# A change to a kernel

A Trainium2 kernel in raw Bass. Each change is traced through the code before it is run; then its result is given, and at the end why.

## The inputs

From the reference program:

~~~python
kernel_name = 'mk_gnn_preln_d4_gnn_r8_bb3ce4'
~~~

The reference program's inputs, by name, type and shape:

~~~text
x: float32 [6250, 64]
src: int32 [206250]
dst: int32 [206250]
edge_type_8: int32 [206250]
edge_weight: float32 [206250]
L0_gnn_W: float32 [64, 64]
L0_gnn_att_src: float32 [4, 16]
L0_gnn_att_dst: float32 [4, 16]
L0_gnn_bias: float32 [64]
L0_gnn_gamma: float32 [64]
L0_gnn_beta: float32 [64]
L1_gnn_weight: float32 [64, 64]
L1_gnn_bias: float32 [64]
L2_gnn_W: float32 [64, 64]
L2_gnn_b: float32 [64]
L3_gnn_basis1: float32 [4, 64, 64]
L3_gnn_comp1: float32 [8, 4]
L3_gnn_root1: float32 [64, 64]
L3_gnn_bias1: float32 [64]
L3_gnn_basis2: float32 [4, 64, 64]
L3_gnn_comp2: float32 [8, 4]
L3_gnn_root2: float32 [64, 64]
L3_gnn_bias2: float32 [64]
~~~

## The kernel

This version passes the check below. Parts that the changes do not touch are left out, as marked.

~~~python
import concourse.bass as bass
from concourse import mybir
from contextlib import ExitStack
NODES = 6250
EDGES = 206250
DIM = 64
HEADS = 4
CH = DIM // HEADS
RELS = 8
BASES = 4
SLOPE = 0.2
EPS = 1e-5
P = 128
WINDOWS = -(-NODES // P)
# ... lines 15 to 17 left out
LASTW = WINDOWS - 1
# ... lines 19 to 21 left out
CHUNKS = WINDOWS // CHUNK
assert CHUNK * CHUNKS == WINDOWS
HALVES = (slice(0, 4 * CHUNK), slice(4 * CHUNK, WINDOWS))
PARTS = 3
WIDE = DIM + 2 * HEADS
TW = 3 * WIDE
BIG = 1e30
RANGE = 80.0
# ... lines 30 to 43 stand in the diff
STOP = 4
def ring_before(j, ring):
    if j >= ring:
        return True, j - ring
    return False, max(i for i in range(NJ) if i % ring == j % ring)
def is_zero(dx):
    return isinstance(dx, int) and dx == 0
def gnn_stack(nc, x, src, dst, etype, eweight, w0, att_src, att_dst, bias0, gamma0, beta0, w1t, b1, w2t, b2,
# ... lines 52 to 57 left out
    codes = nc.dram_tensor("codes", (WINDOWS, 2, CPW, P), bf16, kind="Internal").ap()
    ctx = ExitStack()
    with ctx:
        def sb(name, shape, dt=f32):
            return ctx.enter_context(nc.sbuf_tensor(name, shape, dt))
        def sem(name):
            return ctx.enter_context(nc.semaphore(name))
# ... lines 65 to 68 left out
        tmp = sb("tmp", [P, WINDOWS, DIM])
        Hp = sb("Hp", [P, WINDOWS, TW], bf16)
# ... lines 71 to 91 left out
        onesb = sb("onesb", [P, P], bf16)
        before_b = sb("before_b", [P, P], bf16)
        own_b = sb("own_b", [P, P], bf16)
        rest_b = sb("rest_b", [P, P], bf16)
        iota_i = sb("iota_i", [P, 3 * P], i32)
        iota = sb("iota", [P, 3 * P])
        iotab = sb("iotab", [P, 2 * P], bf16)
# ... lines 99 to 123 left out
        ps = [PS[:, b * 512:(b + 1) * 512] for b in range(8)]
        psb = [b.bitcast(bf16) for b in ps]
        class Carve:
            def __init__(self, at=0):
                self.at = at
            def take(self, n, dt=f32):
                size = n * (2 if dt is bf16 else 4)
                size = -(-size // 32) * 32
                a = self.at
                self.at += size
                assert self.at <= ARENA, self.at
                v = arena[:, a // 4:(a + size) // 4]
                if dt is not f32:
                    v = v.bitcast(dt)
                return v[:, 0:n]
        at_first = agg[:, :, :].rearrange("p w c -> p (w c)")
        basis = at_first[:, 0:2 * BASES * DIM].rearrange("p (n b o) -> p n b o", n=2, b=BASES)
        comp = at_first[:, 512:512 + 2 * RELS * BASES].rearrange("p (n r b) -> p n r b", n=2, r=RELS)
        att = at_first[:, 640:640 + 2 * DIM].rearrange("p (n c) -> p n c", n=2)
        attw = at_first[:, 768:768 + 2 * DIM].rearrange("p (n c) -> p n c", n=2)
        Wall = at_first[:, 896:896 + WCOLS]
        Wrest = at_first[:, 896 + WCOLS:896 + WCOLS + (WCOLS - WSTART[3])]
# ... lines 146 to 149 left out
        hT_first = ewB[:, 0:HTN // 2].bitcast(bf16).rearrange("p (a w b n) -> p a w b n", a=2, w=CHUNK, b=2)
        hT_later = arena[:, 0:HTN // 2].bitcast(bf16).rearrange("p (a w b n) -> p a w b n", a=2, w=CHUNK, b=2)
        cv = Carve()
        ECOLS = COLS + NJ
        gkey, w2 = cv.take(ECOLS), cv.take(ECOLS)
        tg32 = cv.take(ECOLS, bf16)
        rec_at = cv.at
# ... lines 157 to 171 stand in the diff
        cdS = cv.take(3 * CPW, bf16).rearrange("p (t c) -> p t c", t=3)
        cb = cv.take(CPW, bf16)
        tcode = cv.take(2 * P, bf16)
        rc = Carve(raw_at)
        srcI, dstI, typI = (rc.take(COLS, i32) for _ in range(3))
        rc = Carve(rec_at)
        dstB_i, dstB = rc.take(COLS, i32), rc.take(COLS)
# ... lines 179 to 183 left out
        fs, fe, fz = (rc.take(4 * WINDOWS)[0:32].rearrange("p (t w) -> p t w", t=4) for _ in range(3))
        f1, f2, f3, f4 = (rc.take(WINDOWS)[0:32] for _ in range(4))
        cnt_junk = rc.take(WINDOWS * CPW, bf16)
        cv = Carve()
        BC = [cv.take(2 * GS[0] * P, bf16) for _ in range(3)]
        OT = [cv.take(2 * GS[0] * P, bf16) for _ in range(3)]
        OD = [cv.take(GS[0] * P, bf16).rearrange("p (k n) -> p k n", n=P) for _ in range(3)]
        W3W = PARTS * (DIM + HEADS)
        W3 = [cv.take(GS[0] * W3W, bf16).rearrange("p (k c) -> p k c", c=W3W) for _ in range(2)]
        WV = DIM + HEADS
        Wf = [cv.take(GS[0] * WV).rearrange("p (k c) -> p k c", c=WV) for _ in range(2)]
        Rf = [cv.take(GS[0] * WV).rearrange("p (k c) -> p k c", c=WV) for _ in range(2)]
        mx = [cv.take(GS[0] * HEADS).rearrange("p (k c) -> p k c", c=HEADS) for _ in range(2)]
# ... lines 197 to 203 left out
        cv = Carve()
        CD = [cv.take(GS[0] * P, bf16).rearrange("p (k n) -> p k n", n=P) for _ in range(3)]
        CS = [cv.take(GS[0] * P, bf16).rearrange("p (k n) -> p k n", n=P) for _ in range(3)]
        AB = [cv.take(GS[0] * P, bf16) for _ in range(3)]
# ... lines 208 to 214 left out
        cv = Carve()
        rBC = [cv.take(GS[0] * P, bf16) for _ in range(3)]
        rOT = [cv.take(GS[0] * P, bf16) for _ in range(3)]
        RO = [cv.take(GS[0] * 2 * P, bf16).rearrange("p (k n) -> p k n", n=2 * P) for _ in range(2)]
        RW = PARTS * DIM
        RG = [cv.take(GS[0] * RW, bf16).rearrange("p (k c) -> p k c", c=RW) for _ in range(2)]
# ... lines 221 to 229 left out
        cv = Carve(2 * HTN)
        qsrc, qdst, qtyp, qew, qrel = (cv.take(COLS) for _ in range(5))
# ... lines 232 to 240 left out
        late_at = cv.at
# ... lines 242 to 248 left out
        qI = [rc.take(COLS, i32) for _ in range(2)]
        s_load, s_edges, s_x, s_xtail = sem("s_load"), sem("s_edges"), sem("s_x"), sem("s_xtail")
        s_dstrow = sem("s_dstrow")
        s_wts, s_wts3, s_wr = sem("s_wts"), sem("s_wts3"), sem("s_wr")
        s_const, s_pool, s_dve = sem("s_const"), sem("s_pool"), sem("s_dve")
        s_var, s_std, s_centered, s_squared = sem("s_var"), sem("s_std"), sem("s_centered"), sem("s_squared")
        s_h, s_h1, s_hrest, s_h2, s_hparts = sem("s_h"), sem("s_h1"), sem("s_hrest"), sem("s_h2"), sem("s_hparts")
        s_w, s_hT, s_hTc, s_y, s_yc = sem("s_w"), sem("s_hT"), sem("s_hTc"), sem("s_y"), sem("s_yc")
        s_stat, s_statT, s_statD, s_statA, s_runs = (sem(n) for n in (
            "s_stat", "s_statT", "s_statD", "s_statA", "s_runs"))
# ... lines 259 to 265 stand in the diff
        k_fl, k_flp, k_oc, k_mi = sem("k_fl"), sem("k_flp"), sem("k_oc"), sem("k_mi")
        f_bc = [sem(f"f_bc{a}") for a in range(3)]
        f_oht, f_ohd, f_gath, f_whole, f_high, f_rest, f_mid, f_low = (sem(n) for n in (
            "f_oht", "f_ohd", "f_gath", "f_whole", "f_high", "f_rest", "f_mid", "f_low"))
        f_mx, f_exp, f_scat, f_sum, f_accout, f_ohm, f_step = (sem(n) for n in (
            "f_mx", "f_exp", "f_scat", "f_sum", "f_accout", "f_ohm", "f_step"))
        f_mg, f_mstep, f_mmx, f_mexp, f_misc = (sem(n) for n in ("f_mg", "f_mstep", "f_mmx", "f_mexp", "f_misc"))
        r_oht, r_oh, r_gath, r_ev, r_scat, r_sum = (sem(n) for n in (
            "r_oht", "r_oh", "r_gath", "r_ev", "r_scat", "r_sum"))
        z_free, z_s, z_hi, z_rest, z_mid, z_low, z_t, z_tc, z_out, z_done = (sem(n) for n in (
            "z_free", "z_s", "z_hi", "z_rest", "z_mid", "z_low", "z_t", "z_tc", "z_out", "z_done"))
        q_load, q_idx, q_in, q_mm, q_ei, q_eo = (sem(n) for n in ("q_load", "q_idx", "q_in", "q_mm", "q_ei", "q_eo"))
        q_gath = [[sem(f"q{n}_gath{s}") for s in range(STOP)] for n in range(6)]
        q_zp, q_zt, q_zc, q_zo = sem("q_zp"), sem("q_zt"), sem("q_zc"), sem("q_zo")
# ... lines 280 to 290 left out
        def _(sp):
# ... lines 292 to 295 left out
            sp.dma_start(dstB_i, dst[0:1, :].to_broadcast((P, COLS))).then_inc(s_dstrow, 16)
# ... lines 297 to 300 left out
            for n, v in enumerate((bias0, gamma0, beta0, b1, b2, bias1, bias2)):
                sp.dma_start(rows[:, n, :], v.rearrange("(a c) -> a c", a=1).to_broadcast((P, DIM))).then_inc(s_wts3, 16)
            for n, (b, c, rt) in enumerate(((basis1, comp1, root1), (basis2, comp2, root2))):
# ... lines 304 to 306 left out
                sp.dma_start(comp[:, n, :, :].rearrange("p r b -> p (r b)"),
                             c.rearrange("r b -> (r b)").rearrange("(a c) -> a c", a=1)
                             .to_broadcast((P, RELS * BASES))).then_inc(s_wts3, 16)
            with sp.Fori(0, WINDOWS) as d:
# ... lines 311 to 318 left out
            with sp.If(runs > 1):
                for to, of in ((qrel.bitcast(i32), src), (qI[0], dst), (qI[1], etype), (qew, eweight)):
                    sp.dma_start(to, of).then_inc(q_load, 16)
            sp.wait_ge(s_t0, 2)
            sp.dma_start(td.rearrange("(w p) c -> p w c", p=P), dtab[:, :, :]).then_inc(s_table, 16)
            def load_codes(order, both, at):
                sp.wait_ge(s_begin, at + 1)
                with sp.Fori(0, WINDOWS) as d:
                    for g in range(NG):
# ... lines 328 to 331 left out
                        of = codes[bass.ds(d, 1), 0:2 if both else 1, G0[g]:G0[g] + GS[g], :]
                        m = (2 if both else 1) * GS[g] * P
                        sp.dma_start(to[:, 0:m].rearrange("p (t c) -> p t c", t=2 if both else 1),
                                     of.rearrange("o t k n -> o t (k n)")
                                     .to_broadcast((P, 2 if both else 1, GS[g] * P))).then_inc(f_bc[g % 3], 16)
# ... lines 337 to 351 left out
        def _(pool):
# ... lines 353 to 356 left out
            pool.memset(onesb[:, :], 1.0).then_inc(s_const, 1)
# ... lines 358 to 366 left out
            for n in range(2):
                for b in range(BASES):
                    of_base = basis[:, n, b, :][:, None, :].to_broadcast((P, RELS, DIM))
                    of_relation = comp[:, n, :, b][:, :, None].to_broadcast((P, RELS, DIM))
# ... lines 371 to 380 left out
            at = [None, 0]
            def plink(ins, hold=False):
                at[1] += 1
                ins.then_inc(k_pool, 1)
                pool.wait_ge(k_pool, at[0] + at[1])
                if hold:
                    pool.sem_inc(s_held, 1)
            def places(dx, first):
                at[0], at[1] = (0 if first else dx * (PA + PC) - PC), 0
                c = pool.value_load(c0i[0:1, bass.ds(dx, 1)], min_val=0, max_val=COLS - 1)
                plink(pool.tensor_tensor(w2c, w2[:, bass.ds(c, NJ)], pbase[:, 0:1].to_broadcast((P, NJ)), ALU.add))
                plink(pool.tensor_copy(tgc, tg32[:, bass.ds(c, NJ)]), True)
                plink(pool.tensor_scalar(isd, w2c, pbase[:, 1:2], None, ALU.is_equal))
                pool.wait_ge(k_rank, dx * NJ + NJ + 4)
                pool.sem_inc(s_held, 1)
                plink(pool.tensor_copy(rk, rank))
                pool.sem_inc(k_free, 1)
                plink(pool.tensor_scalar(gd, rk, 32.0, None, ALU.is_ge))
                plink(pool.tensor_tensor(gd, gd, isd, ALU.mult), True)
                plink(pool.tensor_scalar(t37, gd, -32.0, None, ALU.mult))
# ... lines 401 to 409 stand in the diff
                pool.wait_ge(k_perm, dx * NJ + NJ)
                plink(pool.tensor_tensor(E[:, :, EW:EW + 1].rearrange("p j c -> p (j c)"), ovb, w2c, ALU.mult))
                plink(pool.tensor_tensor(E[:, :, EW + 1:EW + 2].rearrange("p j c -> p (j c)"), ovb, tgc, ALU.mult))
                plink(pool.tensor_tensor(pbase[:, :], pbase[:, :], pstep[:, :], ALU.add))
                pool.wait_ge(k_oe, dx + 1)
                pool.sem_inc(s_held, 1)
                plink(pool.tensor_scalar(u37, oe, 32.0, 200.0, ALU.is_ge, ALU.mult))
# ... lines 417 to 426 stand in the diff
                at[0], at[1] = base, 0
                pool.wait_ge(k_code, dx + 1)
                pool.sem_inc(s_held, 1)
                plink(pool.tensor_scalar(cb, cdS[:, 1, :], float(P), -float(P), ALU.is_gt, ALU.mult))
                plink(pool.tensor_tensor(cdS[:, 2, :], cdS[:, 1, :], cb, ALU.add))
                plink(pool.tensor_copy(cdA3[:, bass.ds(dx, 1), :].rearrange("p w c -> p (w c)"), cdS[:, 2, :]))
                pool.sem_inc(k_cd, 1)
                assert at[1] == PC
            pool.wait_ge(s_keys, 1)
            places(0, True)
            with pool.Fori(1, WINDOWS) as d:
# ... lines 438 to 442 left out
            def gather_all(n, table, width, by, tables, both=False):
                pool.wait_ge(s_table, 16 * tables)
                with pool.Fori(0, WINDOWS) as w:
                    with pool.Fori(0, COLS // STOP) as i:
# ... lines 447 to 468 left out
            def split_few(of, rest, to, v, hi, mid, lo):
                mlink(pool.tensor_copy(to[:, :, hi:hi + v], of))
                mlink(pool.tensor_tensor(rest, of, to[:, :, hi:hi + v], ALU.subtract))
# ... lines 472 to 474 left out
            def lowest(order, dx, g, v):
                n = dx * NG + g
                sz = GS[g]
                pool.wait_ge(f_mid, order * NN + n + 1)
                pool.tensor_tensor(W3[g % 2][:, 0:sz, 2 * v:3 * v], Rf[g % 2][:, 0:sz, 0:v],
                                   W3[g % 2][:, 0:sz, v:2 * v], ALU.subtract).then_inc(f_low, 1)
            def few_bc(a, n):
                return a[:, :, None].to_broadcast((P, MC, n))
# ... lines 483 to 486 left out
            with pool.Else():
# ... lines 488 to 490 left out
                for g in range(NG):
# ... lines 492 to 496 left out
                    if g == 4:
                        pool.wait_ge(f_mexp, 1)
                        for h in range(HEADS):
                            mlink(pool.tensor_tensor(
                                Wm[:, :, h * CH:(h + 1) * CH], Gm[:, :, h * CH:(h + 1) * CH],
                                Wm[:, :, DIM + h:DIM + h + 1].to_broadcast((P, MC, CH)), ALU.mult))
                        split_few(Wm, Gm[:, :, 0:WV], W3m, WV, 0, WV, 2 * WV)
                with pool.Fori(1, WINDOWS) as d:
# ... lines 505 to 519 left out
            with pool.Else():
# ... lines 521 to 528 left out
                with pool.Fori(1, WINDOWS) as d:
                    for g in range(NG):
                        lowest(1, d, g, DIM)
            for n in (3, 4):
# ... lines 533 to 536 left out
                with pool.Else():
# ... lines 538 to 540 left out
                    with pool.Fori(0, WINDOWS) as d:
# ... lines 542 to 545 left out
        def _(act):
            for n, v in enumerate((att_src, att_dst)):
                act.dma_start(att[:, n, :], v.rearrange("h c -> (h c)").rearrange("(a c) -> a c", a=1)
                              .to_broadcast((P, DIM))).then_inc(s_wts, 16)
# ... lines 550 to 552 left out
            def squares_and_roots(n):
                for h, ws in enumerate(HALVES):
                    act.wait_ge(s_centered, 2 * n + h + 1)
                    act.activation(Y[:, ws, 0:DIM], tmp[:, ws, :], ACT.Square).then_inc(s_squared, 1)
# ... lines 557 to 560 left out
            def parts_of_h(n):
                for h, ws in enumerate(HALVES):
                    act.wait_ge(s_h, 2 * n + h + 1)
                    act.activation(Hp[:, ws, DIM:2 * DIM], Hn[:, ws, :], ACT.Copy).then_inc(s_h1, 1)
                for h, ws in enumerate(HALVES):
                    act.wait_ge(s_hrest, 2 * n + h + 1)
                    act.activation(Hp[:, ws, 2 * DIM:3 * DIM], tmp[:, ws, :], ACT.Copy).then_inc(s_h2, 1)
# ... lines 568 to 582 left out
            act.sem_inc(k_rank, 4)
            act.sem_inc(k_tdma, 16)
            act.sem_inc(k_tcode, 1)
            def rank_column(dx, j):
                act.wait_ge(k_pref, dx * NJ + j + 1)
                act.activation(junk[:, j % 4, :], ps[j % 4][:, 0:KEYS], ACT.Relu, bias=m256[:, 0:1],
                               accum_out=rank[:, j:j + 1]).then_inc(k_rank, 1)
            def evict_codes(dx):
                act.wait_ge(k_perm, dx * NJ + 2 * NJ)
                act.wait_ge(k_tr, dx + 1)
                by_field = ps[4][:, 0:EW].rearrange("p (f c) -> p f c", f=REC)
# ... lines 594 to 596 left out
                act.activation(m0[:, bass.ds(dx, 1), 0:REC].rearrange("p w f -> p (w f)"),
                               by_field[0:32, :, CPW], ACT.Copy)
                act.activation(m0[:, bass.ds(dx, 1), REC:REC + 2].rearrange("p w f -> p (w f)"),
                               ps[4][0:32, EW:EW + 2], ACT.Copy).then_inc(k_code, 1)
# ... lines 601 to 603 left out
                act.activation(tcode[0:CPW, :], psb[5][0:CPW, 0:2 * P], ACT.Copy).then_inc(k_tcode, 1)
            for j in range(NJ):
                rank_column(0, j)
            def sort_body(dx, first, last):
                for j in range(NJ):
                    if not last:
                        if j == 0:
                            act.wait_ge(k_free, dx + 1)
# ... lines 612 to 618 stand in the diff
                sort_body(d, False, False)
            sort_body(LASTW, False, True)
            evict_codes(LASTW)
            evict_turned(LASTW)
            act.wait_ge(s_runs, 1)
            runs = act.value_load(runs_i[0:1, 0:1], min_val=1, max_val=2)
            def highest(order, dx, g, v):
# ... lines 626 to 639 left out
            with act.If(runs > 1):
                with act.Fori(0, WINDOWS) as w:
                    with act.Fori(0, COLS) as i:
                        act.wait_ge(q_ei, w * COLS + i + 1)
                        act.activation(qx[:, 0:HEADS], qx[:, 8:8 + HEADS], ACT.Exp).then_inc(q_eo, 1)
            with act.Else():
                exponents(0, 0)
                def attend(dx, first, last):
                    for g in range(NG):
# ... lines 649 to 652 left out
                        elif not last:
                            exponents(dx + 1, 0)
                        if first and g == 3:
# ... lines 656 to 658 left out
                with act.Fori(1, LASTW) as d:
# ... lines 660 to 665 left out
            with act.If(runs < 2):
                with act.Fori(0, WINDOWS) as d:
# ... lines 668 to 680 left out
            with act.If(runs < 2):
                with act.Fori(0, WINDOWS) as d:
# ... lines 683 to 689 left out
            for n in (3, 4):
                o = n - 3
                act.wait_ge(s_begin, n + 1)
                with act.If(runs < 2):
# ... lines 694 to 701 left out
                    def high_of_sums(dx):
                        act.wait_ge(z_s, dx + (o * WINDOWS + 1))
                        act.activation(Zp[:, RELS, :], Hp[:, bass.ds(dx, 1), 0:RW].rearrange("p w c -> p (w c)"), ACT.Copy)
# ... lines 705 to 713 left out
                    def relate(dx, first, last):
                        for g in range(NG):
                            if g < NG - 1:
                                gathered(dx, g + 1)
                            elif not last:
                                gathered(dx + 1, 0)
                            if not first:
# ... lines 721 to 731 left out
                    with act.Fori(1, LASTW) as d:
# ... lines 733 to 741 left out
        def _(pe):
            def turn(n):
                width = (WIDE, DIM, DIM)[n]
                hT = hT_first if n == 0 else hT_later
                def flips(c):
# ... lines 747 to 750 left out
                    for j in range(CHUNK):
                        for b in range(2):
                            to = (2 * (j % 4) + b) * P
                            last = pe.transpose(psb[j // 4 + 2 * (v % 2)][:, to:to + P],
                                                Hp[:, c * CHUNK + j, (1 - b) * DIM:(3 - b) * DIM], identb[:, :])
# ... lines 756 to 771 left out
            pe.wait_ge(s_const, 8)
            turn(0)
            pe.wait_ge(s_c0, 1)
            pe.transpose(ps[4][0:2, 0:P], c0f[:, :], ident[:, :]).then_inc(s_c0T, 1)
            pe.wait_ge(s_stat, 1)
            pe.transpose(ps[5][0:9, 0:P], stat[:, :], ident[:, :]).then_inc(s_statT, 1)
            pe.sem_inc(k_perm, NJ)
# ... lines 779 to 800 stand in the diff
                pe.matmul(ps[6][:, 0:NJ], before_b[:, :], ovb, start=True, stop=True)
                pe.matmul(ps[6][:, NJ:2 * NJ], onesb[:, :], ovb, start=True, stop=True).then_inc(k_ovp, 1)
            def turn_codes(dx):
                pe.wait_ge(k_cd, dx + 1)
                pe.wait_ge(k_tcode, dx + 1)
                pe.sem_inc(s_held, 1)
# ... lines 807 to 820 stand in the diff
            sort_body(0, True, False)
            with pe.Fori(1, LASTW) as d:
                sort_body(d, False, False)
            sort_body(LASTW, False, True)
            turn_codes(LASTW)
            pe.wait_ge(k_fl, 1)
            pe.matmul(ps[0][0:32, 0:4 * WINDOWS], before_b[0:32, 0:32], fl.rearrange("p t w -> p (t w)"),
                      start=True, stop=True)
            pe.matmul(ps[1][0:32, 0:4 * WINDOWS], onesb[0:32, 0:32], fl.rearrange("p t w -> p (t w)"),
# ... lines 830 to 843 left out
            def add_all(n, v):
                with pe.Fori(0, WINDOWS) as w:
                    with pe.Fori(0, COLS) as i:
# ... lines 847 to 866 left out
            with pe.If(runs > 1):
                with pe.Fori(0, WINDOWS) as w:
                    with pe.Fori(0, COLS) as i:
# ... lines 870 to 875 left out
            def gather(order, dx, g, attends):
                n = dx * NG + g
                v = WIDE if attends else DIM
                sz = GS[g]
                pe.wait_ge(f_oht, n + (order * NN + 4))
                pe.wait_ge(f_whole, n + (2 * order * NN + 1))
                for k in range(sz):
                    c = G0[g] + k
                    to = bank_at(g, k)
                    for a in range(PARTS):
                        if c < WINDOWS:
                            rhs = Hp[:, c, a * v:(a + 1) * v]
                        else:
                            rhs = Hp[:, bass.ds(dx, 1), a * v:(a + 1) * v].rearrange("p w c -> p (w c)")
                        last = pe.matmul(to[:, 0:v], OT[g % 3][:, k * P:(k + 1) * P], rhs, start=(a == 0),
                                         stop=(a == PARTS - 1 and not attends))
                    if attends:
                        for a in range(PARTS):
                            last = pe.matmul(to[:, DIM:WIDE], OT[g % 3][:, (sz + k) * P:(sz + k + 1) * P],
# ... lines 895 to 914 left out
            def edge_pass(order, v, used, attends):
                def body(dx, last):
                    for g in range(NG):
                        if g < NG - 2:
                            gather(order, dx, g + 2, attends)
                        elif not last:
# ... lines 921 to 924 left out
                with pe.Fori(0, LASTW) as d:
# ... lines 926 to 1074 left out
        def _(dve):
# ... lines 1076 to 1080 left out
            def bc(a, n):
                return a[:, :, None].to_broadcast((*a.shape, n)) if len(a.shape) == 2 else \
                    a[:, :, :, None].to_broadcast((*a.shape, n))
# ... lines 1084 to 1089 left out
            def center(v):
                n = norms[0]
                norms[0] += 1
                for ws in HALVES:
                    link(dve.tensor_reduce(st[:, 0, ws], v[:, ws, :], AX.X, ALU.add))
                    link(dve.tensor_scalar(st[:, 0, ws], st[:, 0, ws], 1.0 / DIM, None, ALU.mult))
                    dve.tensor_tensor(tmp[:, ws, :], v[:, ws, :], bch(st[:, 0, ws]), ALU.subtract).then_inc(s_centered, 1)
# ... lines 1097 to 1114 left out
            def norm_relu(v):
                center(v)
                for ws in HALVES:
                    dve.scalar_tensor_tensor(out=Hn[:, ws, :], in0=tmp[:, ws, :], scalar=0.0, in1=bch(st[:, 2, ws]),
# ... lines 1119 to 1149 left out
            link(dve.tensor_copy(iotab[:, :], iota_i[:, 0:2 * P]))
            link(dve.tensor_scalar(iotab1[:, :], iotab[:, :], 1.0, None, ALU.add))
# ... lines 1152 to 1159 left out
            link(dve.scalar_tensor_tensor(out=own_b[:, :], in0=ident[:, :], scalar=256.0, in1=before_b[:, :],
                                          op0=ALU.mult, op1=ALU.add))
            link(dve.tensor_scalar(rest_b[:, :], own_b[:, :], -1.0, 1.0, ALU.mult, ALU.add))
# ... lines 1163 to 1193 left out
            key, win = gkey[:, 0:COLS], w2[:, 0:COLS]
# ... lines 1195 to 1213 left out
            dve.memset(gkey[:, COLS:], PADKEY)
            dve.memset(w2[:, COLS:], PADKEY)
            dve.memset(tg32[:, COLS:], 0.0)
            dve.memset(rec3[:, COLS:, :], 0.0)
            dve.tensor_scalar(rec3[:, 0:COLS, 1], dr, 1.0, None, ALU.add)
            dve.tensor_scalar(rec3[:, 0:COLS, 0], sr, 1.0, None, ALU.add)
            link(dve.tensor_copy(rec3[:, 0:COLS, 2], ewraw))
            link(dve.tensor_tensor(ewraw, ewraw, rec3[:, 0:COLS, 2], ALU.subtract))
            link(dve.tensor_copy(rec3[:, 0:COLS, 3], ewraw))
            link(dve.tensor_tensor(rec3[:, 0:COLS, 4], ewraw, rec3[:, 0:COLS, 3], ALU.subtract))
            dve.memset(kbase, 0.0)
            dve.memset(zero37, 0.0)
            dve.memset(pbase[:, 0:2], 0.0)
            dve.memset(pbase[:, 2:4], float(WINDOWS))
# ... lines 1228 to 1304 stand in the diff
            for t in range(4):
                dve.tensor_scalar(fs[:, t, :], m0[:, :, 6], 32.0 * t, None, ALU.is_equal)
            link(dve.tensor_scalar(f1, m0[:, :, 1], 0.0, None, ALU.is_gt))
            link(dve.tensor_tensor(fl, fs, f1[:, None, :].to_broadcast((32, 4, WINDOWS)), ALU.mult))
            dve.sem_inc(k_fl, 1)
            link(dve.memset(fz, 0.0))
            dve.wait_ge(k_flp, 1)
# ... lines 1312 to 1328 left out
            for w in range(WINDOWS):
                last = dve.tensor_scalar(OC[:, w, :], iota[0:32, :], f3[:, w:w + 1], None, ALU.is_equal)
# ... lines 1331 to 1348 left out
            for to, of in ((mrel, m_dst), (msrel, m_src)):
                link(dve.tensor_tensor(m_t, of, m_far, ALU.add))
                link(dve.tensor_tensor(to[:, :, :], m_t[:, None, :].to_broadcast((P, WINDOWS, MC)),
                                       bc(winrow[:, :], MC), ALU.subtract))
            link(dve.tensor_tensor(mtyp8[:, :, :], iota[:, 0:8][:, None, :].to_broadcast((P, MC, 8)), bc(m_typ, 8),
                                   ALU.is_equal))
# ... lines 1355 to 1369 left out
            link(dve.tensor_copy(amax[:, :, :], stA[:, 0:4][:, None, :].to_broadcast((P, WINDOWS, HEADS))))
# ... lines 1371 to 1380 left out
            def highest_scores():
# ... lines 1382 to 1387 left out
                four = ident[:, None, :].to_broadcast((P, HEADS, P))
# ... lines 1389 to 1391 left out
                with dve.Fori(0, WINDOWS) as w:
                    with dve.Fori(0, COLS // STOP) as i:
                        for s in range(STOP):
                            count = index_column(0, w, i, s)
                            dve.tensor_scalar(qSf, iota[:, 0:P], qrel[:, bass.ds(i * STOP + s, 1)], None, ALU.is_equal)
# ... lines 1397 to 1399 left out
                            dve.tensor_tensor(qDg, four, bc(qG[:, DIM:DIM + HEADS], P), ALU.mult)
# ... lines 1401 to 1411 left out
            def every_edge(n, kind, v):
                dve.tensor_copy(qrel, qsrc if kind == "count" else qdst)
                settle()
                with dve.Fori(0, WINDOWS) as w:
# ... lines 1416 to 1522 left out
            def flink(ins):
                at[1] += 1
                ins.then_inc(f_step, 1)
                dve.wait_ge(f_step, at[0] + at[1])
            def turned_one_hots(dx, g, order, both, one_hot, of):
# ... lines 1528 to 1537 left out
                dve.tensor_scalar(one_hot[g % 3][:, 0:m], of[g % 3][:, 0:m], pidx[:, 1:2], None,
                                  ALU.is_equal).then_inc(made, 1)
            def edge_pass(order, ofs, v, h_links, attends):
# ... lines 1541 to 1577 left out
                def rest(dx, g):
                    n = dx * NG + (order * NN + g)
                    sz = GS[g]
# ... lines 1581 to 1758 left out
            def relation_pass(o, ofs):
# ... lines 1760 to 1769 left out
                def take_sums(dx):
# ... lines 1771 to 1778 left out
                    dve.tensor_tensor(Zs, Zs, bc(per, DIM), ALU.mult).then_inc(z_s, 1)
# ... lines 1780 to 1829 left out
            for n in (3, 4):
# ... lines 1831 to 1839 left out
                if n == 3:
                    dve.wait_ge(s_table, 16 * 5)
                    link(dve.tensor_tensor(tmp[:, :, :], wide, along(5), ALU.add))
                    for ws in HALVES:
                        dve.tensor_scalar(Hn[:, ws, :], tmp[:, ws, :], 0.0, None, ALU.max).then_inc(s_h, 1)
# ... lines 1845 to 1880 left out
~~~

## The check

Each version is built for the chip and then run in the instruction-level simulator with its race detector on. The run must end, and the outputs must be finite and agree with the reference within bounds. A version can fail by a data race, a semaphore race, a deadlock, NaN or inf, wrong values, a read of memory that it has not written, or a refusal by the build. The simulator fills memory that was never written with NaN and refuses most reads of bytes that still belong to an earlier tile.

## Change 1, to the kernel above

~~~diff
--- before.py
+++ after.py
@@ -30,14 +30,16 @@
 NJ = 37
 KEYS = 4 * WINDOWS
 CPW = WINDOWS + 1
-COLV = WINDOWS + 2
+COLV = WINDOWS + 3
 GS = (10, 8, 8, 8, 8, 8)
 G0 = (0, 10, 18, 26, 34, 42)
 NG = len(GS)
 assert sum(GS) == CPW
 MC = 3
-CRING = 8
-LAG = 12
+LAG = 24
+BATCHES = ((0, 8), (8, 16), (16, 24), (24, 32), (32, NJ))
+NB = len(BATCHES)
+NA = NJ - 2
 REC = 5
 EW = REC * COLV
 PADKEY = -1.0e6
@@ -157,15 +159,19 @@
         rec = cv.take(ECOLS * REC, bf16)
         rec3 = rec.rearrange("p (j f) -> p j f", f=REC)
         raw_at = cv.at
-        E = cv.take(NJ * (EW + 3), bf16).rearrange("p (j c) -> p j c", j=NJ)
+        E = cv.take(NJ * (EW + 4), bf16).rearrange("p (j c) -> p j c", j=NJ)
         cv.at = max(cv.at, raw_at + 3 * 6464)
         small_at = cv.at
-        cum = cv.take(CRING * KEYS, bf16).rearrange("p (r k) -> p r k", r=CRING)
-        OS = cv.take(CRING * P, bf16).rearrange("p (r k) -> p r k", r=CRING)
+        OK = Hp[:, :, :].rearrange("p w c -> p (w c)")[:, 0:NJ * KEYS].rearrange("p (j k) -> p j k", k=KEYS)
+        CU = at_first[:, 0:(NJ - 1) * KEYS // 2].bitcast(bf16).rearrange("p (j k) -> p j k", k=KEYS)
+        OS = tmp[:, :, :].rearrange("p w c -> p (w c)")[:, 0:NJ * P // 2].bitcast(bf16).rearrange(
+            "p (j n) -> p j n", n=P)
+        OCOL = cv.take(NJ * COLV, bf16).rearrange("p (j c) -> p j c", c=COLV)
         junk = cv.take(4 * KEYS, bf16).rearrange("p (r k) -> p r k", r=4)
-        keym, rank, rk, w2c, isd, gd, t37, r2, colv, slot, oe, oscan, zero37, u37 = (cv.take(NJ) for _ in range(14))
+        keym4, colv4, slot4 = (cv.take(NJ * 4, bf16).rearrange("p (j t) -> p j t", t=4) for _ in range(3))
+        rank, rk, w2c, isd, gd, t37, r2, colv, slot, oe, oscan, zero37, u37 = (cv.take(NJ) for _ in range(13))
         tgc, ovb = cv.take(NJ, bf16), cv.take(NJ, bf16)
-        recc = cv.take(NJ * REC, bf16).rearrange("p (j f) -> p j f", f=REC)
+        rec4 = cv.take(NJ * REC * 4, bf16).rearrange("p (j f t) -> p j f t", f=REC, t=4)
         kbase = cv.take(1)
         pbase = cv.take(4)
         pstep = cv.take(4)
@@ -259,7 +265,8 @@
         s_c0, s_c0T, s_keys = sem("s_c0"), sem("s_c0T"), sem("s_keys")
         s_self, s_pself, s_t0, s_th = sem("s_self"), sem("s_pself"), sem("s_t0"), sem("s_th")
         s_held, s_table, s_begin, s_out = sem("s_held"), sem("s_table"), sem("s_begin"), sem("s_out")
-        k_step, k_cum, k_pref, k_rank, k_free = (sem(n) for n in ("k_step", "k_cum", "k_pref", "k_rank", "k_free"))
+        k_step, k_oh, k_cum, k_pref, k_rank, k_free = (sem(n) for n in (
+            "k_step", "k_oh", "k_cum", "k_pref", "k_rank", "k_free"))
         k_pool, k_ov, k_ovp, k_oe, k_slot = (sem(n) for n in ("k_pool", "k_ov", "k_ovp", "k_oe", "k_slot"))
         k_exp, k_perm, k_code, k_ew, k_cd = (sem(n) for n in ("k_exp", "k_perm", "k_code", "k_ew", "k_cd"))
         k_tr, k_tcode, k_tdma = sem("k_tr"), sem("k_tcode"), sem("k_tdma")
@@ -401,9 +408,9 @@
                 plink(pool.tensor_tensor(r2, rk, t37, ALU.add), True)
                 plink(pool.tensor_scalar(ovb, r2, 32.0, None, ALU.is_ge))
                 pool.sem_inc(k_ov, 1)
-                pool.wait_ge(k_exp, dx * NJ + NJ)
+                pool.wait_ge(k_exp, dx * NB + NB)
                 pool.sem_inc(s_held, 1)
-                plink(pool.tensor_copy(recc, rec3[:, bass.ds(c, NJ), :]), True)
+                plink(pool.tensor_copy(rec4, rec3[:, bass.ds(c, NJ), :][:, :, :, None].to_broadcast((P, NJ, REC, 4))), True)
                 plink(pool.tensor_scalar(colv, gd, pbase[:, 2:3], None, ALU.mult))
                 plink(pool.tensor_tensor(colv, colv, w2c, ALU.add))
                 plink(pool.tensor_tensor(slot, r2, tgc, ALU.add))
@@ -417,10 +424,12 @@
                 plink(pool.tensor_tensor(u37, u37, oe, ALU.add))
                 plink(pool.tensor_tensor(u37, u37, slot, ALU.subtract))
                 plink(pool.tensor_tensor(u37, u37, ovb, ALU.mult))
-                plink(pool.tensor_tensor(slot, slot, u37, ALU.add), True)
+                plink(pool.tensor_tensor(slot4, slot[:, :, None].to_broadcast((P, NJ, 4)),
+                                         u37[:, :, None].to_broadcast((P, NJ, 4)), ALU.add), True)
                 plink(pool.tensor_scalar(u37, colv, -1.0, float(CPW), ALU.mult, ALU.add))
                 plink(pool.tensor_tensor(u37, u37, ovb, ALU.mult))
-                plink(pool.tensor_tensor(colv, colv, u37, ALU.add))
+                plink(pool.tensor_tensor(colv4, colv[:, :, None].to_broadcast((P, NJ, 4)),
+                                         u37[:, :, None].to_broadcast((P, NJ, 4)), ALU.add))
                 pool.sem_inc(k_slot, 1)
                 assert at[1] == PA
             def untyped_codes(dx, base):
@@ -612,7 +621,7 @@
                         rank_column(dx + 1, j)
                     if j == 1 and not first:
                         evict_codes(dx - 1)
-                    if j == 28 and not first:
+                    if j == 34 and not first:
                         evict_turned(dx - 1)
             sort_body(0, True, False)
             with act.Fori(1, LASTW) as d:
@@ -779,22 +788,23 @@
             pe.sem_inc(k_tr, 1)
             pe.wait_ge(s_keys, 1)
             def prefix(dx, j, first):
-                pe.wait_ge(k_cum, dx * NJ + j + 1)
+                if j % 8 == 0:
+                    pe.wait_ge(k_oh, dx * NB + j // 8 + 1)
+                if j > 1:
+                    pe.wait_ge(k_cum, dx * NA + j - 1)
                 here, i = ring_before(j, 4)
                 if here or not first:
                     pe.wait_ge(k_rank, dx * NJ + (i + 5 if here else i + 5 - NJ))
                 to = ps[j % 4][:, 0:KEYS]
-                if j == 0:
-                    last = pe.matmul(to, own_b[:, :], cum[:, 0, :], start=True, stop=True)
-                else:
-                    pe.matmul(to, own_b[:, :], cum[:, j % CRING, :], start=True, stop=False)
-                    last = pe.matmul(to, rest_b[:, :], cum[:, (j - 1) % CRING, :], start=False, stop=True)
-                last.then_inc(k_pref, 1)
+                if j > 0:
+                    pe.matmul(to, onesb[:, :], (OK if j == 1 else CU)[:, j - 1, :], start=True, stop=False)
+                pe.matmul(to, own_b[:, :], OK[:, j, :], start=(j == 0), stop=True).then_inc(k_pref, 1)
             def permute(dx, j):
-                pe.wait_ge(k_exp, dx * NJ + j + 1 + NJ)
+                if j % 8 == 0:
+                    pe.wait_ge(k_exp, dx * NB + j // 8 + 1 + NB)
                 if j == 0 and not is_zero(dx):
                     pe.wait_ge(k_ew, dx)
-                pe.matmul(ps[4][:, 0:EW + 2], OS[:, j % CRING, :], E[:, j, 0:EW + 2],
+                pe.matmul(ps[4][:, 0:EW + 2], OS[:, j, :], E[:, j, 0:EW + 2],
                           start=(j == 0), stop=(j == NJ - 1)).then_inc(k_perm, 1)
             def overflow(dx):
                 pe.wait_ge(k_ov, dx + 1)
@@ -807,14 +817,15 @@
                 pe.transpose(psb[5][0:CPW, 0:P], cdS[:, 0, :], identb[:, :])
                 pe.transpose(psb[5][0:CPW, P:2 * P], cdS[:, 2, :], identb[:, :]).then_inc(k_tr, 1)
             def sort_body(dx, first, last):
-                for t in range(NJ + LAG):
-                    if t < NJ and not last:
+                for t in range(NJ):
+                    if not last:
                         prefix(dx + 1, t, False)
-                    if t == 3:
+                    if t == 10:
                         overflow(dx)
                     if t >= LAG:
-                        permute(dx, t - LAG)
-                    if t == 22 and not first:
+                        for j in range(3 * (t - LAG), min(3 * (t - LAG) + 3, NJ)):
+                            permute(dx, j)
+                    if t == 33 and not first:
                         turn_codes(dx - 1)
             for j in range(NJ):
                 prefix(0, j, True)
@@ -1228,77 +1239,103 @@
             dve.memset(pstep[:, 0:1], -1000.0)
             dve.memset(pstep[:, 1:2], 1.0)
             link(dve.memset(pstep[:, 2:4], -1.0))
-            dve.sem_inc(k_exp, NJ)
+            dve.sem_inc(k_exp, NB)
             dve.sem_inc(s_keys, 1)
             at = [None, 0]
             def klink(ins):
                 at[1] += 1
                 ins.then_inc(k_step, 1)
                 dve.wait_ge(k_step, at[0] + at[1])
+            def fours(of):
+                return bc(of, 4)
+            def compare(to, iota_of, codes4):
+                sz, n = to.shape[1], to.shape[2]
+                return dve.tensor_tensor(to.rearrange("p k (n t) -> p k n t", t=4),
+                                         iota_of[:, 0:n].rearrange("p (n t) -> p n t", t=4)[:, None, :, :]
+                                         .to_broadcast((P, sz, n // 4, 4)),
+                                         codes4[:, :, None, :].to_broadcast((P, sz, n // 4, 4)), ALU.is_equal)
             def keys_of(dx):
                 c = dve.value_load(c0i[0:1, bass.ds(dx, 1)], min_val=0, max_val=COLS - 1)
                 if not is_zero(dx):
-                    dve.wait_ge(k_cum, dx * NJ)
-                klink(dve.tensor_scalar(keym, gkey[:, bass.ds(c, NJ)], kbase[:, 0:1], None, ALU.add))
+                    dve.wait_ge(k_oh, dx * NB)
+                klink(dve.tensor_scalar(keym4, fours(gkey[:, bass.ds(c, NJ)]), kbase[:, 0:1], None, ALU.add))
                 klink(dve.tensor_scalar(kbase, kbase, -256.0, None, ALU.add))
-            def cumulate(dx, j, first):
-                here, i = ring_before(j, CRING)
-                if here:
-                    dve.wait_ge(k_pref, dx * NJ + i + 2)
-                elif not first:
-                    dve.wait_ge(k_pref, dx * NJ + (min(i + 2, NJ) - NJ))
-                if j == 0:
-                    dve.tensor_scalar(cum[:, 0, :], iotab[:, 0:KEYS], keym[:, 0:1], None, ALU.is_equal).then_inc(k_cum, 1)
-                else:
-                    dve.wait_ge(k_cum, dx * NJ + j)
-                    dve.scalar_tensor_tensor(out=cum[:, j % CRING, :], in0=iotab[:, 0:KEYS], scalar=keym[:, j:j + 1],
-                                             in1=cum[:, (j - 1) % CRING, :], op0=ALU.is_equal,
-                                             op1=ALU.add).then_inc(k_cum, 1)
+            def key_hots(dx, b):
+                a, z = BATCHES[b]
+                if not is_zero(dx):
+                    dve.wait_ge(k_pref, dx * NJ + (min(z + 1, NJ) - NJ))
+                compare(OK[:, a:z, :], iotab, keym4[:, a:z, :]).then_inc(k_oh, 1)
             def overflow(dx):
                 dve.wait_ge(k_ovp, dx + 1)
                 klink(dve.tensor_tensor_scan(oscan, ps[6][:, NJ:2 * NJ], zero37, 0.0, ALU.add, ALU.add))
                 klink(dve.tensor_tensor(oe, oscan, ps[6][:, 0:NJ], ALU.add))
                 klink(dve.tensor_tensor(oe, oe, ps[6][:, NJ:2 * NJ], ALU.subtract))
                 dve.sem_inc(k_oe, 1)
-            def expand(dx, j):
-                if j == 0:
-                    dve.wait_ge(k_slot, dx + 1)
-                here, i = ring_before(j, CRING)
-                dve.wait_ge(k_perm, dx * NJ + (i + 1 + NJ if here else i + 1))
-                dve.scalar_tensor_tensor(out=E[:, j, 0:EW].rearrange("p (f c) -> p f c", f=REC),
-                                         in0=iotab[:, 0:COLV][:, None, :].to_broadcast((P, REC, COLV)),
-                                         scalar=colv[:, j:j + 1],
-                                         in1=recc[:, j, :][:, :, None].to_broadcast((P, REC, COLV)),
-                                         op0=ALU.is_equal, op1=ALU.mult)
-                dve.tensor_scalar(OS[:, j % CRING, :], iotab[:, 0:P], slot[:, j:j + 1], None,
-                                  ALU.is_equal).then_inc(k_exp, 1)
+            def columns_hot(dx):
+                dve.wait_ge(k_slot, dx + 1)
+                dve.wait_ge(k_exp, dx * NB + NB)
+                klink(compare(OCOL, iotab, colv4))
+            def cumulate(dx, j):
+                if j == 1 or j % 8 == 0:
+                    dve.wait_ge(k_oh, dx * NB + j // 8 + 1)
+                if j > 1:
+                    dve.wait_ge(k_cum, dx * NA + j - 1)
+                dve.tensor_tensor(CU[:, j, :], OK[:, j, :], (OK if j == 1 else CU)[:, j - 1, :],
+                                  ALU.add).then_inc(k_cum, 1)
+            def fields(a, z):
+                to = (P, z - a, REC, COLV // 4, 4)
+                dve.tensor_tensor(E[:, a:z, 0:EW].rearrange("p j (f n t) -> p j f n t", f=REC, t=4),
+                                  OCOL[:, a:z, :].rearrange("p j (n t) -> p j n t", t=4)[:, :, None, :, :].to_broadcast(to),
+                                  rec4[:, a:z, :, :][:, :, :, None, :].to_broadcast(to), ALU.mult)
+            def expand(dx, b, keys):
+                a, z = BATCHES[b]
+                if b == 0:
+                    dve.wait_ge(k_perm, dx * NJ + NJ)
+                if keys:
+                    key_hots(dx + 2, b)
+                j = max(a, 1)
+                for c in range(a, z, 2):
+                    e = min(c + 2, z)
+                    fields(c, e)
+                    if keys and j < min(z, NJ - 1):
+                        cumulate(dx + 2, j)
+                        j += 1
+                    last = compare(OS[:, c:e, :], iotab, slot4[:, c:e, :])
+                    if e == z:
+                        last.then_inc(k_exp, 1)
+                    if keys and j < min(z, NJ - 1):
+                        cumulate(dx + 2, j)
+                        j += 1
+                if keys and j < min(z, NJ - 1):
+                    cumulate(dx + 2, j)
             def evict_weights(dx):
                 dve.wait_ge(k_code, dx + 1)
                 by_field = ps[4][:, 2 * COLV:EW].rearrange("p (f c) -> p c f", f=3)[:, 0:CPW, :]
                 dve.tensor_reduce(ewB[:, bass.ds(dx * CPW, CPW)], by_field, AX.X, ALU.add).then_inc(k_ew, 1)
-            def sort_body(dx, first, last):
-                for t in range(NJ + LAG):
-                    if t < NJ and not last:
-                        if t == 0:
-                            keys_of(dx + 1)
-                        cumulate(dx + 1, t, False)
-                    if t == 3:
-                        overflow(dx)
-                    if t == 6 and not first:
-                        evict_weights(dx - 1)
-                    if t >= LAG:
-                        expand(dx, t - LAG)
+            def sort_body(dx, first, keys):
+                overflow(dx)
+                if not first:
+                    evict_weights(dx - 1)
+                if keys:
+                    keys_of(dx + 2)
+                columns_hot(dx)
+                for b in range(NB):
+                    expand(dx, b, keys)
             at[0], at[1] = 0, 0
-            keys_of(0)
-            for j in range(NJ):
-                cumulate(0, j, True)
-            at[0], at[1] = 2, 0
-            sort_body(0, True, False)
-            with dve.Fori(1, LASTW) as d:
-                at[0], at[1] = d * 5 + 2, 0
-                sort_body(d, False, False)
-            at[0], at[1] = LASTW * 5 + 2, 0
-            sort_body(LASTW, False, True)
+            for d in range(2):
+                keys_of(d)
+                for b in range(NB):
+                    key_hots(d, b)
+                    for j in range(max(BATCHES[b][0], 1), min(BATCHES[b][1], NJ - 1)):
+                        cumulate(d, j)
+            at[0], at[1] = 4, 0
+            sort_body(0, True, True)
+            with dve.Fori(1, LASTW - 1) as d:
+                at[0], at[1] = d * 6 + 4, 0
+                sort_body(d, False, True)
+            at[0], at[1] = (LASTW - 1) * 6 + 4, 0
+            sort_body(LASTW - 1, False, False)
+            sort_body(LASTW, False, False)
             evict_weights(LASTW)
             dve.wait_ge(k_code, WINDOWS)
             link(dve.tensor_copy(m0[:, :, 7], iota[0:32, 0:WINDOWS]))
~~~

### Trace

1. The hunks, in order.
 - Constants: COLV 51 to 52, EW 255 to 260, CRING dropped, LAG 24, BATCHES of 8, 8, 8, 8 and 5 columns, NB = 5, NA = 35.
 - Arena: E is wider; cum and the ring OS go. OK lies in Hp, CU in at_first (agg), OS in tmp. New: OCOL, keym4, colv4, slot4, rec4.
 - Semaphores: k_oh is new.
 - Pool: k_exp is counted in NB; rec4, slot4 and colv4 are written four-fold.
 - ACT: evict_turned moves to j == 34.
 - PE: prefix uses onesb on CU plus own_b on OK. permute waits per batch, three permutes per step from t = 24; overflow at t = 10, turn_codes at t = 33.
 - DVE: batched one-hots, cumulate, fields, expand; keys run two windows ahead.

2. Sizes. WINDOWS = 49, KEYS = 196. OK takes 37*196 = 7252 bf16 of Hp's 49*216 = 10584. OS takes 2368 floats of tmp's 3136. CU takes 36*98 = 3528 floats of agg, whose declaration is left out. In the arena, old cum, OS, 14 vectors and recc are 3136+2048+2240+384 = 7808 bytes. New OCOL, three four-fold tiles, 13 vectors and rec4 are 3872+960+2080+1504 = 8416. E's end moves from raw_at+19392 to raw_at+19536. Growth is 752 bytes; ARENA is left out, so no total can be formed.

3. Is the PSUM output still within a bank? permute writes EW+2 = 262 fp32, under 512. `by_field` at CPW = 50 is inside COLV = 52. Closed.

4. Are the bf16 codes exact? Keys of interest are 0..195, columns 0..51, slots 0..127, all integers under 256. Larger values round without falling below 256. CU counts reach at most 36. Closed.

5. Does the prefix give the same sum? rest_b is 1 - own_b, so own_b@cum[j] + rest_b@cum[j-1] equals own_b@OK[j] + onesb@cum[j-1]. For j = 0, `start=(j == 0)` starts the bank; for j > 0 the onesb matmul has start=True. For j = 1 the operand is OK[0], which is why CU[0] is never written. Closed.

6. Are the operands of `fields` legal? The written shape has four free dims. E's (f n t) is contiguous because 52 = 13*4; in OCOL (n t) merges; in rec4 (j f) merges at step 4. Each operand folds to three or fewer free dims. Whether the builder folds them is not printed; nothing printed refuses them. DVE tensor_tensor with two SBUF inputs is ordinary.

7. k_step counts. Start: two keys_of, 4 links. A body has overflow 3, keys_of 2, columns_hot 1 = 6. Body 0 ends at 10 = 1*6+4. Bodies 0..46 end at 286 = 47*6+4. Body 47 adds 4 and body 48 continues from there. Closed.

8. k_cum and k_oh. cumulate j = 1..35 gives 35 increments, matching NA. prefix j waits for dx*35+j-1, which is CU[j-1]. In a batch of 8 there are 8 slots for cumulate and a tail; in the last, 6 slots for 32..35. Closed. Overwriting: key_hots waits until prefix z of the previous window is complete, covering both OK[z-1] and CU[z-1].

9. Can Hp, agg and tmp be taken during the sort? turn(0) reads Hp on PE before `s_c0T`, and the DVE needs c0i. The lines that would show the weights' last use and any earlier filling of Hp are left out. Not decided here.

10. Opening. DVE makes window 0, then window 1, where key_hots(1, b) waits on k_pref for 9, 17, 25, 33, 37. PE runs prefix(0, 0..36), freed by ACT's ranks. k_pref reaches 37, k_oh 10, k_cum 70. Nothing sticks.

11. Window 0 body, first trips. PE at t = 0 runs prefix(1,0), waiting for k_rank 37+36+5-37 = 41, which is 4+37. At t = 4 it needs rank_column(1,0), freed by Pool's k_free. At t = 10 `overflow(0)` waits for k_ov, which Pool gives before its k_exp wait. DVE's overflow, then Pool's slots, then columns_hot(0) follow. Closed.

12. Middle trips: does batching fit the PE order? expand(0, b, True) begins with `key_hots(dx + 2, b)`, which waits for k_pref >= 2*37 + min(z+1, 37) - 37.
 - b = 0: 46, prefix(1,8), t = 8.
 - b = 1: 54, t = 16.
 - b = 2: 62, prefix(1,24), issued at t = 24 before the permutes of that step.
 - b = 3: 70, prefix(1,32), issued at t = 32. Permutes through t = 31 reach j = 23, batch 2. At t = 32 j = 24 needs batch 3, and prefix(1,32) stands before it. This just closes.

13. Last batch, b = 4, z = 37: the wait is k_pref >= 74, so prefix(1,36) must complete, which PE issues at t = 36. When does PE first need batch 4? At t = 34, `range(3 * (t - LAG), min(3 * (t - LAG) + 3, NJ))` is range(30, 33), so permute(0, 32) is there. Since 32 % 8 == 0 it executes `pe.wait_ge(k_exp, dx * NB + j // 8 + 1 + NB)`, that is 0+4+1+5 = 10.

14. Who can bring k_exp to 10? `dve.sem_inc(k_exp, NB)` gives 5, and batches 0..3 bring it to 9. The tenth comes from `last.then_inc(k_exp, 1)` at the end of expand(0, 4, True), behind key_hots(2, 4). At that point PE has issued prefix(1, 0..34), so k_pref is 37+35 = 72. The DVE waits for 74, and PE waits for k_exp 10 before t = 35.

15. Could another path break the loop? `keys` is True in sort_body(0, True, True). k_pref is incremented only by prefix in the printed lines, and prefix(1,35) and prefix(1,36) stand behind the blocked wait in PE's own stream. Both waits are sequencer waits in program order. The cycle does not depend on timing.

16. Remaining places. E's reuse is guarded by `dve.wait_ge(k_perm, dx * NJ + NJ)`. OS's reuse comes after the same wait. ACT's evict_turned(dx-1) at j = 34 follows rank 34, whose prefix comes after turn_codes at t = 33, so there is no loop there.

17. Weighing. The certain fault is the cycle in the first sort body: PE at permute(0, 32) with k_exp 9 of 10, DVE at key_hots(2, 4) with k_pref 72 of 74. Open risks are the reuse of Hp and agg and the folding of four free dims; neither is shown to fail. The forecast is a hang.

Verdict before the run: it deadlocks (chance of passing: 4 in 100).

### Result

The version deadlocked.

~~~text
DeadlockException: Deadlock detected!
simulate(): machine quiescent with 13 timeline(s) still parked — deadlock:
  Core 0: PE waits for DVE, DVE waits for PE.
  The program has branches, so an instruction said to be still to come may never run.
  Core 0: PE is stuck at I-3437 (Matmult, kernel.py:807): k_exp (Sem152) is 9 and must be >= 10. DVE I-10751 (TensorTensor, kernel.py:1253) would add 1, but comes 11 instructions after I-10736, where DVE is stuck; 15 more instructions would add to it.
  Core 0: DVE is stuck at I-10736 (TensorTensor, kernel.py:1253): k_pref (Sem144) is 72 and must be >= 74. PE I-3441 (Matmult, kernel.py:801) would add 1, but comes 3 instructions after I-3437, where PE is stuck; 38 more instructions would add to it.
  Core 0: PL is stuck at I-563 (EventSemaphore, just before kernel.py:403): k_rank (Sem145) is 76 and must be >= 7
~~~

## Trying a fix

Steps 13 and 14 found this fault: PE's k_exp 9 of 10 is permute(0, 32), and DVE's k_pref 72 of 74 is key_hots(2, 4). The last five permutes must follow prefix(1, 36). The PL line is cut after "must be >= 7"; Pool merely waits behind the cycle.

~~~diff
--- before.py
+++ after.py
@@ -824,5 +824,6 @@
                         overflow(dx)
                     if t >= LAG:
-                        for j in range(3 * (t - LAG), min(3 * (t - LAG) + 3, NJ)):
+                        for j in range(min(3 * (t - LAG), BATCHES[-1][0]),
+                                       NJ if t == NJ - 1 else min(3 * (t - LAG) + 3, BATCHES[-1][0])):
                             permute(dx, j)
                     if t == 33 and not first:
~~~

Permutes 0 to 31 keep their steps, t = 34 stops at 31, t = 35 has none, and t = 36 issues 32 to 36 behind the last prefix. All 37 are still issued once, in order, so start, stop and k_perm hold. Batches 0 to 3 already had their prefixes ahead. No space is added. The remaining risk is a hidden fault in the borrowed Hp, agg or tmp, whose other uses are partly left out. Chance of passing: 77 in 100.

The patched version passed the check.

The patched version passed the check; it was not run on a chip. The run confirms that holding permutes 32 to 36 until t = 36 ends the cycle, and no hidden fault showed in Hp, agg or tmp. The patch cures the fault and keeps the batches. It gives up issuing permutes 32 to 35 between the last prefixes, also in the body of `LASTW - 1`, where `keys` is False and nothing asks for it.

## Why change 1 failed

The rule comes from the code and the message: no engine's stream may hold an increment behind a wait that the partner can meet only after that increment. Before the change, DVE's `cumulate` at step t asked for prefix t - 7 (for t below 8, a prefix of the window before) and PE's permute at step t for the expansion of t - 12, so both were already within reach. A chip would hang too (not run); the Trainium skill's hang guide names unsatisfiable semaphore waits as a cause.

The trace in hindsight. The forecast was right, by the real cause. Steps 13 and 14 decided it, after step 12 showed batch 3 just closing at 70.

Step 2 is false: "E's end moves from raw_at+19392 to raw_at+19536" and "Growth is 752 bytes". 37*264*2 = 19536 rounds up to 19552 in `take`, so growth is 160 + 608 = 768 bytes.

Step 2's total and step 9 rested on left-out lines; step 6 left the folding of dims open. The run reached simulation, so the build accepted both the space and those operands. The failing run does not settle the reuse of Hp, agg and tmp; the patched version keeps those placements and passes the check.

To carry over. When per-item handshakes between two in-order engines become batches, compute for each batch, the short last one included, the awaited count and compare it with what the partner has issued before it first needs that batch.
